# A change to a kernel

A Trainium2 kernel in raw Bass. Each change is traced through the code before it is run; then its result is given, and at the end why.

## The inputs

The reference program's inputs, by name, type and shape:

~~~text
L0_attn_x: float32 [8, 512, 128]
L0_attn_gamma: float32 [128]
L0_attn_beta: float32 [128]
L0_attn_w_ih: float32 [768, 128]
L0_attn_w_hh: float32 [768, 256]
L0_attn_b_ih: float32 [768]
L0_attn_b_hh: float32 [768]
L0_attn_w_out: float32 [128, 256]
L0_attn_b_out: float32 [128]
L0_ffn_gate_W: float32 [8, 128]
L0_ffn_gate_b: float32 [8]
L0_ffn_wi_W: float32 [512, 128]
L0_ffn_wi_b: float32 [512]
L0_ffn_wo_W: float32 [128, 512]
L0_ffn_wo_b: float32 [128]
L0_ffn_lora_A: float32 [8, 4, 128]
L0_ffn_lora_B: float32 [8, 512, 4]
L1_attn_W_in: float32 [1040, 128]
L1_attn_b_in: float32 [1040]
L1_attn_in_ln_w: float32 [128]
L1_attn_in_ln_b: float32 [128]
L1_attn_W_out: float32 [128, 256]
L1_attn_out_ln_w: float32 [128]
L1_attn_out_ln_b: float32 [128]
L1_attn_smear_factor: float32 [16]
L1_attn_log_scale: float32 [16]
L1_ffn_w_gate: int32 [384, 128]
L1_ffn_w_up: int32 [384, 128]
L1_ffn_w_down: int32 [128, 384]
~~~

## The kernel

This version passes the check below. Parts that the changes do not touch are left out, as marked.

~~~python
from contextlib import ExitStack
import concourse.bass as bass
from concourse import mybir
F32 = mybir.dt.float32
BF16 = mybir.dt.bfloat16
FP16 = mybir.dt.float16
I32 = mybir.dt.int32
U32 = mybir.dt.uint32
ALU = mybir.AluOpType
ACT = mybir.ActivationFunctionType
AX = mybir.AxisListType
P = 128
B, S, D = 8, 512, 128
NT = S // P
# ... lines 15 to 36 left out
def build(nc, x_d, gamma_d, beta_d, w_ih_d, w_hh_d, b_ih_d, b_hh_d, w_out_d, b_out_d,
# ... lines 38 to 41 left out
    with top:
        def sb(ctx, name, shape, dt=F32):
            return ctx.enter_context(nc.sbuf_tensor(name, shape, dt))
# ... lines 45 to 48 left out
        half = sb(top, "half", [P, B * NT])
# ... lines 50 to 97 left out
        def token_scales(pool, tmp, step, view, done=0):
            var, tmp, rr, power = view(MV[:, :, 1]), view(tmp[:, :]), view(RR[:, :]), view(half[:, :])
# ... lines 100 to 102 left out
        def row_scales(pool, moments, tmp, scales, step, done):
            n = moments.shape[1]
            power = half[:, 0:2 * n].rearrange("p (n k) -> p n k", k=2)
            pool.tensor_scalar(tmp[:, :, 0], moments[:, :, 1], EPS, None, ALU.add).then_inc(step.sem, 1)
            pool.tensor_scalar(tmp[:, :, 1], moments[:, :, 1], 1.0 + EPS, EPS * EPS, ALU.mult, ALU.add).then_inc(step.sem, 1)
# ... lines 108 to 150 left out
        with ctx:
# ... lines 152 to 190 left out
            block = ctx.enter_context(nc.Block())
            @block.sync
# ... lines 193 to 214 left out
            @block.gpsimd
            def _(pool):
                pool.memset(ident[:, :], 0.0).then_inc(consts.sem, 1)
                pool.memset(half[:, :], -0.5).then_inc(consts.sem, 1)
# ... lines 219 to 238 left out
            @block.tensor
# ... lines 240 to 266 left out
            @block.scalar
            def _(act):
# ... lines 269 to 278 left out
                act.activation(warm[:, :], half[:, 0:1], ACT.Tanh).then_inc(warmed.sem, 1)
# ... lines 280 to 299 left out
            @block.vector
# ... lines 301 to 367 left out
        with ctx:
# ... lines 369 to 542 left out
            block = ctx.enter_context(nc.Block())
            @block.sync
# ... lines 545 to 581 left out
            @block.gpsimd
            def _(pool):
                def scale(u, i):
# ... lines 585 to 588 left out
                    pool.tensor_tensor(r_s[:, :], r_t[:, :], half[:, 0:1], ALU.pow).then_inc(rs[i].sem, 1)
# ... lines 590 to 617 left out
            @block.tensor
# ... lines 619 to 803 left out
            @block.scalar
            def _(act):
                act.activation(warm[:, :], half[:, 0:1], ACT.Tanh).then_inc(warmed.sem, 1)
# ... lines 807 to 883 left out
            @block.vector
# ... lines 885 to 1122 left out
        def layer_norm_scale(eng, mv, rt, rs, step, b, k):
            eng.tensor_tensor(rt[:, :], mv[:, :, 1], eps[:, :], ALU.add).then_inc(step.sem, 1)
            eng.wait_ge(step.sem, step.value(eng, b, k + 1))
            eng.tensor_tensor(rs[:, :], rt[:, :], half[:, 0:NT], ALU.pow).then_inc(step.sem, 1)
# ... lines 1127 to 1136 left out
        with ctx:
# ... lines 1138 to 1246 left out
            block = ctx.enter_context(nc.Block())
# ... lines 1248 to 1299 left out
            @block.sync
            def _(sp):
                def project(b, p):
                    at = slice(b, b + 1) if isinstance(b, int) else bass.ds(b, 1)
                    one = lambda ap: ap.rearrange("o a n -> (o a) n") if len(ap.shape) == 3 else ap.rearrange("o s a n -> (o s) a n")
                    def head_rows(dram, s):
                        return one(dram[at])[s, :, :].rearrange("(h d) n -> d h n", d=DH)
                    for c in range(2):
                        sp.wait_ge(parts.sem, parts.value(sp, b, 4 * (c + 1)))
                        sp.dma_start(one(qd[at])[:, c * P:(c + 1) * P, :].rearrange("s p n -> p s n"),
                                     PQ[:, c, :, :]).then_inc(q_out.sem, 16)
                    sp.wait_ge(kaT.sem, kaT.value(sp, b))
                    sp.dma_start(one(ad[at]), KAT[:, :]).then_inc(a_out.sem, 16)
                    if not (isinstance(b, int) and b < 2):
                        sp.wait_ge(e_ps.sem, sp.snap(b * (NI * NG4) - NI * NG4))
                    sp.wait_ge(q_out.sem, q_out.value(sp, b))
                    for r, part in enumerate((0, 0, 0, 1, 1, 2)):
                        sp.dma_start(QS[r * DH:(r + 1) * DH, p, :, :], head_rows(qd, part)).then_inc(stack_in[p].sem, 16)
                    for c in range(2):
                        sp.wait_ge(parts.sem, parts.value(sp, b, 8 + 4 * (c + 1)))
                        sp.dma_start(one(kd[at])[:, c * P:(c + 1) * P, :].rearrange("s p n -> p s n"),
                                     PK[:, c, :, :]).then_inc(k_out.sem, 16)
                    sp.wait_ge(a_out.sem, a_out.value(sp, b))
                    sp.dma_start(KS[96:KF, p, :, :], one(ad[at]).rearrange("(h r) n -> r h n", r=6)).then_inc(stack_in[p].sem, 16)
                    sp.wait_ge(k_out.sem, k_out.value(sp, b))
                    for r, part in enumerate((0, 1, 2, 0, 1, 0)):
                        sp.dma_start(KS[r * DH:(r + 1) * DH, p, :, :], head_rows(kd, part)).then_inc(stack_in[p].sem, 16)
                sp.wait_ge(ones_set.sem, 1)
                for p in range(2):
                    sp.dma_start(QS[96:KM, p, :, :], onesb[:, :].unsqueeze(1).to_broadcast([KM - 96, HEADS, S])).then_inc(stack_in[p].sem, 16)
                project(0, 0)
                project(1, 1)
                with sp.Fori(1, B // 2) as q:
                    for p in range(2):
                        project(sp.snap(q * 2 + p), p)
            @block.gpsimd
            def _(pool):
                pool.memset(onesb[:, :], 1.0).then_inc(ones_set.sem, 1)
                pool.memset(tri[:, :], 1.0).then_inc(acon.sem, 1)
                pool.memset(ones[:, :], 1.0).then_inc(acon.sem, 1)
                pool.memset(maskU[:, :], 0.0).then_inc(acon.sem, 1)
                pool.memset(maskL[:, :], 0.0).then_inc(acon.sem, 1)
                pool.memset(onesw[:, :], 1.0).then_inc(acon.sem, 1)
                pool.wait_ge(acon.sem, 5)
                pool.wait_ge(aaggr.sem, aaggr.value(pool, 0))
                token_scales(pool, rta, arst.sem, by_sequences(0, 1), 0)
                pool.wait_ge(arst.sem, arst.value(pool, 0))
                pool.memset(VV[:, :, :, :, DH:32], 0.0).then_inc(acon.sem, 1)
                pool.memset(KA[:, :, :, :], 1.0).then_inc(acon.sem, 1)
                pool.memset(QA[:, :, :, :], 1.0).then_inc(acon.sem, 1)
                pool.wait_ge(acon.sem, 8)
                pool.memset(VV[:, :, :, :, DH:DH + 1], 1.0).then_inc(acon.sem, 1)
                pool.affine_select(out=tri[:, :], in_=tri[:, :], compare_op=ALU.is_ge, fill=0.0, base=0,
                                   pattern=[[1, P]], channel_multiplier=-1).then_inc(acon.sem, 1)
                pool.affine_select(out=maskU[:, :], in_=maskU[:, :], compare_op=ALU.is_ge, fill=NEG_BIG, base=0,
                                   pattern=[[-1, P]], channel_multiplier=1).then_inc(acon.sem, 1)
                pool.affine_select(out=maskL[:, :], in_=maskL[:, :], compare_op=ALU.is_ge, fill=NEG_BIG, base=0,
                                   pattern=[[1, P]], channel_multiplier=-1).then_inc(acon.sem, 1)
                pool.wait_ge(acon.sem, 12)
                def scales(b):
                    pool.wait_ge(aaggr.sem, aaggr.value(pool, b))
                    token_scales(pool, rta, arst.sem, by_sequences(b, b + 1), 2 * b)
                    pool.wait_ge(arst.sem, arst.value(pool, b))
                def split(b, i):
                    c = i % 2
                    if i < 2:
                        src, dst = QF, PQ
                        hold(pool, qk.sem, qk.value(pool, b, i + 1))
                        if not (isinstance(b, int) and b == 0):
                            hold(pool, q_out.sem, q_out.before(pool, b))
                    else:
                        src, dst = KK, PK
                        hold(pool, kk2.sem, kk2.value(pool, b, c + 1))
                        if not (isinstance(b, int) and b == 0):
                            hold(pool, k_out.sem, k_out.before(pool, b))
                    pool.tensor_copy(dst[:, c, 0, :], src[:, c, :]).then_inc(parts.sem, 1)
                    pool.wait_ge(parts.sem, parts.value(pool, b, 4 * i + 1))
                    pool.tensor_tensor(RES[:, :], src[:, c, :], dst[:, c, 0, :], ALU.subtract).then_inc(parts.sem, 1)
                    hold(pool, parts.sem, parts.value(pool, b, 4 * i + 2))
                    pool.tensor_copy(dst[:, c, 1, :], RES[:, :]).then_inc(parts.sem, 1)
                    pool.wait_ge(parts.sem, parts.value(pool, b, 4 * i + 3))
# ... lines 1381 to 1387 stand in the diff
                def nothing(*_):
                    pass
                def scale(b, i):
                    _, m, r_t, r_s = sets[i]
                    pool.wait_ge(mv[i].sem, mv[i].value(pool, b))
                    layer_norm_scale(pool, m, r_t, r_s, rs[i], b, 0)
                def output(b, p, i):
                    if i == 10:
# ... lines 1396 to 1409 stand in the diff
                        one = slice(b, b + 1) if isinstance(b, int) else bass.ds(b, 1)
                        x = by_sequence[:, :, one, :].rearrange("p t o d -> p (t o) d")
                        pool.tensor_tensor(x, x, T[:, :, :], ALU.add).then_inc(x3.sem, 1)
                sequences(pool, nothing, nothing, nothing, nothing, nothing, output, nothing, project_qk, nothing)
            @block.tensor
# ... lines 1415 to 1428 stand in the diff
                        p_y = p_a[:, 0:NT * HEADS].rearrange("p (t h) -> p t h", t=NT)
# ... lines 1430 to 1443 stand in the diff
                            pe.wait_ge(qk.sem, qk.value(pe, b, 3))
                            pe.wait_ge(sg.sem, sg.value(pe, b))
                        p_p = p_b[:, 0:NT * HEADS].rearrange("p (t h) -> p t h", t=NT)
                        for k in range(t + 1):
                            last = pe.matmul(p_p[:, t, :], (tri if k == t else ones)[:, :], SG[:, k, :],
# ... lines 1449 to 1455 stand in the diff
                        for t in range(NT):
# ... lines 1457 to 1463 stand in the diff
                            if before is None:
                                pe.wait_ge(ka.sem, ka.value(pe, 2 * b))
                            else:
                                pe.wait_ge(gT.sem, gT.value(pe, before))
                        if t == 1:
                            if before is None:
                                pe.wait_ge(kaT.sem, kaT.value(pe, 2 * b))
                            else:
                                pe.wait_ge(t_kept.sem, t_kept.value(pe, before))
                        if t >= 2:
                            pe.wait_ge(sp_.sem, sp_.value(pe, b, t - 1))
                        bank = PS[:, 7 - t % 2, :]
                        pe.matmul(bank, XT[:, p, t * P:(t + 1) * P], winT[:, 2 * DE:4 * DE], start=True, stop=False)
                        pe.matmul(bank, onesw[:, :], bv3[:, :], start=False, stop=True).then_inc(vp_ps.sem, 1)
                def max_item(b, p, g, it, n):
                    k = NI * g + FIRST[it] + n
                    bank = p_x[:, k % 2, :]
                    w = (NT - it) * P
                    heads = ITEMS[it][n]
                    if not (isinstance(b, int) and b == 0 and k < 2):
                        pe.wait_ge(mx_.sem, mx_.value(pe, b, k - 1))
                    q = slice((NT - 1 - it) * P, (NT - it) * P)
                    for a, i in enumerate(heads):
                        pe.matmul(bank[:, a * w:(a + 1) * w], QS[0:KM, p, 4 * g + i, q], KS[0:KM, p, 4 * g + i, 0:w],
                                  start=(a == 0), stop=False, skip_group_check=True)
                    for a, i in enumerate(heads):
                        last = pe.matmul(bank[:, (a + 1) * w - P:(a + 1) * w], identb[:, :], maskU[:, :],
                                         start=False, stop=True, skip_group_check=True)
                    last.then_inc(s_ps.sem, 1)
                def exp_item(b, p, g, j, n):
                    k = NI * g + FIRST[j] + n
                    bank = p_e[:, k % 2, :]
                    w = (NT - j) * P
                    heads = ITEMS[j][n]
                    if not (isinstance(b, int) and b == 0 and k < 2):
                        pe.wait_ge(ex.sem, ex.value(pe, b, k - 1))
                    for a, i in enumerate(heads):
                        pe.matmul(bank[:, a * w:(a + 1) * w], KS[0:KF, p, 4 * g + i, j * P:(j + 1) * P], QS[0:KF, p, 4 * g + i, j * P:S],
                                  start=(a == 0), stop=False, skip_group_check=True)
                    for a, i in enumerate(heads):
                        last = pe.matmul(bank[:, a * w:a * w + P], identb[:, :], maskL[:, :],
# ... lines 1505 to 1511 stand in the diff
                        for t in range(NT):
                            last = pe.transpose(p_m.bitcast(BF16)[:, t * P:(t + 1) * P], QA[:, t, :, :].rearrange("p i r -> p (i r)"), identb[:, :])
                        last.then_inc(m_ps.sem, 1)
                def stacks(b, p, g):
                    if g == 0:
                        loaded = b * (STACK_DMAS * 8) + (STACK_DMAS * 16 - STACK_DMAS * 8 * p + 16)
                        pe.wait_ge(stack_in[p].sem, loaded if isinstance(b, int) else pe.snap(loaded))
                def maxima(b, p, g, it, n):
                    if it == 0 and n == 0:
                        stacks(b, p, g)
                    max_item(b, p, g, it, n)
                def times_v(b, p, g, j):
                    pe.wait_ge(ex.sem, ex.value(pe, b, NI * g + FIRST[j + 1]))
                    for i in range(4):
                        last = pe.matmul(p_o[32 * i:32 * i + 32, j * P:S], VV[:, p, j, 4 * g + i, :], PT[:, j % 2, i, 0:S - j * P],
                                         start=(j == 0), stop=(j == NT - 1), tile_position=(0, 32 * i), skip_group_check=True)
                    return last
                def item(b, p, g, j, n, ahead):
                    if j == 0:
                        pe.wait_ge(m_in.sem, m_in.value(pe, b, 4 * g + n + 1))
                    if ahead:
                        maxima(*ahead, j, n)
                    exp_item(b, p, g, j, n)
                    if j >= 1 and n == len(ITEMS[j]) - 1:
                        if j == 1:
                            if g == 0:
                                pe.wait_ge(vv.sem, vv.value(pe, b))
                            if not (isinstance(b, int) and b == 0 and g == 0):
                                pe.wait_ge(o_kept.sem, o_kept.value(pe, b, g))
                        times_v(b, p, g, j - 1)
                def values_late(b, p, g, k):
                    if k == 0:
                        times_v(b, p, g, NT - 1).then_inc(o_ps.sem, 1)
                def heads_out(b, p, g, k):
                    if k == 3:
                        pe.wait_ge(o_kept.sem, o_kept.value(pe, b, g + 1))
                        if not (isinstance(b, int) and b == B - 1 and g == NG4 - 1):
                            pe.wait_ge(m_in.sem, m_in.value(pe, b, 4 * (g + 2)))
                        else:
                            pe.wait_ge(on.sem, on.value(pe, b, g))
                        for t in range(NT):
# ... lines 1553 to 1559 stand in the diff
                            after = b + 3 if isinstance(b, int) else pe.snap(b + 3)
                            done = ka if c else kaT
                            pe.wait_ge(done.sem, done.value(pe, after))
                        else:
                            pe.wait_ge(sp_.sem, NT * min(b + 2, B))
                            if b == B - 1:
                                pe.wait_ge(t_kept.sem, t_kept.value(pe, b - 1))
                        for t in range(NT):
# ... lines 1568 to 1574 stand in the diff
                            for c in range(2):
                                last = pe.matmul(p_w[:, t, :], GT[:, c, t * P:(t + 1) * P], waoT[:, c, :], start=(c == 0), stop=(c == 1))
                        if half:
                            last.then_inc(w_ps.sem, 1)
                def nothing(*_):
                    pass
                sequences(pe, item, nothing, values_late, heads_out, rows_of_maxima, output, project_v, project_qk, maxima)
            @block.scalar
            def _(act):
                act.activation(warm[:, :], half[:, 0:1], ACT.Tanh).then_inc(warmed.sem, 1)
# ... lines 1585 to 1594 stand in the diff
                        if c < 2:
                            act.activation(QF[:, c, :], PS[:, 7 - c, :], ACT.Identity, scale=qsc[:, 4 + c:5 + c],
# ... lines 1597 to 1617 stand in the diff
                def nothing(*_):
                    pass
                def item(b, p, g, j, n, ahead):
                    w = (NT - j) * P
                    heads = ITEMS[j][n]
                    k = NI * g + FIRST[j] + n
                    act.wait_ge(e_ps.sem, e_ps.value(act, b, k + 1))
                    act.activation(PT[:, j % 2, heads[0]:heads[-1] + 1, 0:w],
                                   p_e[:, k % 2, 0:len(heads) * w].rearrange("p (a w) -> p a w", w=w),
                                   ACT.Exp).then_inc(ex.sem, 1)
                def values_late(b, p, g, k):
                    if k == 1:
# ... lines 1630 to 1645 stand in the diff
                    dve.bn_stats(STa[:, t, :], X[:, t * B + b, :]).then_inc(astats.sem, 1)
                def moments_out(b):
                    dve.wait_ge(astats.sem, astats.value(dve, b))
                    for t in range(NT):
                        dve.bn_aggr(MV[:, t * B + b, :], STa[:, t, :]).then_inc(aaggr.sem, 1)
                def value_bias():
                    dve.tensor_copy(bvp[:, 0, :], bvpy[:, 0:2 * DE]).then_inc(bv.sem, 1)
                    dve.wait_ge(bv.sem, 1)
                    dve.tensor_tensor(bvr[:, 0, :], bvpy[:, 0:2 * DE], bvp[:, 0, :], ALU.subtract).then_inc(bv.sem, 1)
                    dve.wait_ge(bv.sem, 2)
                    dve.tensor_copy(bvp[:, 1, :], bvr[:, 0, :]).then_inc(bv.sem, 1)
                    dve.wait_ge(bv.sem, 3)
                    dve.tensor_tensor(bvp[:, 2, :], bvr[:, 0, :], bvp[:, 1, :], ALU.subtract).then_inc(bv.sem, 1)
                    dve.wait_ge(bv.sem, 4)
                    dve.tensor_scalar(bvr[:, 0, :], bvp[:, 0, :], ident[:, 0:1], None, ALU.mult).then_inc(bv.sem, 1)
                    dve.wait_ge(bv.sem, 5)
                    dve.scalar_tensor_tensor(bvr[:, 1, :], bvp[:, 1, :], ident[:, 1:2], bvr[:, 0, :], ALU.mult, ALU.add).then_inc(bv.sem, 1)
                    dve.wait_ge(bv.sem, 6)
                    dve.scalar_tensor_tensor(bv3[:, :], bvp[:, 2, :], ident[:, 2:3], bvr[:, 1, :], ALU.mult, ALU.add).then_inc(bv.sem, 2)
                dve.wait_ge(x_back0.sem, x_back0.value(dve, NT - 1))
                for t in range(NT):
                    moments(0, t)
                moments_out(0)
                def project_qk(b, p, i):
                    for pair in {0: (0, 1), 1: (2, 3)}.get(i, ()) and ({0: (0, 1), 1: (2, 3)}[i],):
                        if i == 0:
                            dve.wait_ge(arst.sem, arst.value(dve, b))
                            if not (isinstance(b, int) and b == 0):
                                dve.wait_ge(xnT_ps.sem, xnT_ps.before(dve, b))
                        for t in pair:
                            if isinstance(b, int):
                                at = slice(t * B + b, t * B + b + 1)
                            else:
                                at = bass.ds(dve.snap(b + t * B), 1)
# ... lines 1680 to 1728 stand in the diff
                    k = NI * g + FIRST[it] + n
                    w = (NT - it) * P
                    heads = ITEMS[it][n]
                    dve.wait_ge(s_ps.sem, s_ps.value(dve, b, k + 1))
                    dve.tensor_reduce(MX[:, g % 2, heads[0]:heads[-1] + 1, NT - 1 - it], p_x[:, k % 2, 0:len(heads) * w].rearrange("p (a w) -> p a w", w=w),
                                      AX.X, ALU.max, negate=True).then_inc(mx_.sem, 1)
                def maxima(b, p, g, it, n):
                    reduce_item(b, g, it, n)
                def max_parts(b, p, g, k):
                    part = lambda r: QA[:, :, :, r].rearrange("p t i -> p i t")
                    mx = MX[:, g % 2, :, :]
                    if k == 0:
                        dve.wait_ge(mx_.sem, mx_.value(dve, b, NI * (g + 1)))
                        if not (isinstance(b, int) and b == 0 and g == 0):
                            dve.wait_ge(m_ps.sem, m_ps.value(dve, b, g))
                        dve.tensor_copy(part(3), mx).then_inc(qa.sem, 1)
                    if k == 1:
                        dve.wait_ge(qa.sem, qa.value(dve, b, 5 * g + 1))
                        dve.tensor_tensor(MR[:, :, :], mx, part(3), ALU.subtract).then_inc(qa.sem, 1)
                    if k == 2:
                        dve.wait_ge(qa.sem, qa.value(dve, b, 5 * g + 2))
                        dve.tensor_copy(part(4), MR[:, :, :]).then_inc(qa.sem, 1)
                    if k == 3:
                        dve.wait_ge(qa.sem, qa.value(dve, b, 5 * g + 3))
                        dve.tensor_tensor(part(5), MR[:, :, :], part(4), ALU.subtract).then_inc(qa.sem, 2)
                def nothing(*_):
                    pass
                def item(b, p, g, j, n, ahead):
                    if ahead:
                        maxima(*ahead, j, n)
                def heads_out(b, p, g, k):
                    o4 = p_m.rearrange("p (t h d) -> p t h d", t=NT, h=4)
                    if k == 4:
                        dve.wait_ge(oT_ps.sem, oT_ps.value(dve, b, g + 1))
                        if g == 0 and not (isinstance(b, int) and b < 2):
                            dve.wait_ge(gT.sem, gT.value(dve, b, -2))
                        dve.reciprocal(RS_[:, :, :], o4[:, :, :, DH]).then_inc(rden.sem, 1)
                    if k == 5:
                        dve.wait_ge(rden.sem, rden.value(dve, b, g + 1))
                        dve.tensor_tensor(ON[:, p, :, 4 * g:4 * g + 4, :], o4[:, :, :, 0:DH],
                                          RS_[:, :, :].unsqueeze(3).to_broadcast([P, NT, 4, DH]), ALU.mult).then_inc(on.sem, 1)
                def stats(i, src, b, ts):
                    for t in ts:
                        dve.bn_stats(sets[i][0][:, t, :], src[:, t, :]).then_inc(st[i].sem, 1)
                def aggregate(i, b):
                    s_t, m, _, _ = sets[i]
                    hold(dve, st[i].sem, st[i].value(dve, b))
                    for t in range(NT):
                        dve.bn_aggr(m[:, t, :], s_t[:, t, :]).then_inc(mv[i].sem, 1)
                def normal(i, dst, src, b, ts, done):
                    _, m, _, r_s = sets[i]
                    dve.wait_ge(rs[i].sem, rs[i].value(dve, b))
                    for t in ts:
# ... lines 1782 to 1804 stand in the diff
                    if i == 43:
                        normal(1, T, N1, b, (2, 3), n2)
                sequences(dve, item, max_parts, nothing, heads_out, nothing, output, project_v, project_qk, maxima)
        ctx = ExitStack()
        with ctx:
            XF = sb(ctx, "XF_e", [P, 2, NT, D])
            XH = sb(ctx, "XH_e", [P, 2, S], FP16)
            XL = sb(ctx, "XL_e", [P, 2, S], FP16)
            TG = sb(ctx, "TG", [P, 2, S])
            SGU = sb(ctx, "SGU", [P, 2, S])
            HU = sb(ctx, "HU", [P, 2, NH, S])
            DT = sb(ctx, "DT", [P, S])
            N1 = sb(ctx, "N1_e", [P, 2, NT, D])
            sets = []
            for i in range(2):
                sets.append((sb(ctx, f"ste{i}", [P, NT, 6]), sb(ctx, f"mve{i}", [P, NT, 2]), sb(ctx, f"rt_e{i}", [P, NT]),
                             sb(ctx, f"rs_e{i}", [P, 2, NT]), sb(ctx, f"nb_e{i}", [P, 2, NT])))
            warm = sb(ctx, "warm5", [P, 1])
            p_in = PS[:, 0, :]
            p_gu = PS[:, 1:5, :].rearrange("p (k o) n -> p k o n", o=2)
            p_dn = PS[:, 5, :]
            p_out = PS[:, 6:8, :]
            st = [signal(f"e_stats{i}", NT) for i in range(2)]
            mv = [signal(f"e_moments{i}", NT) for i in range(2)]
            sc = [signal(f"e_scale{i}", 4) for i in range(2)]
            xf = signal("xf_normal", NT)
            xT_ps = signal("xfT_ps_e")
            xh = signal("x_high_ready")
            xl = signal("x_low_ready")
            gu_ps = signal("gate_up_ps", 2 * NH)
            tg = signal("swiglu_tanh_ready", NH)
            sgr = signal("swiglu_gate_ready", NH)
            hu = signal("hidden_ready", NH)
            dn_ps = signal("downT_ps")
            dt = signal("downT_kept")
            out_ps = signal("down_ps")
            n1 = signal("e_n1_ready", NT)
            x4 = signal("x4_ready")
            stored = signal("stored", 16)
            block = ctx.enter_context(nc.Block())
            @block.sync
            def _(sp):
                for b in range(B):
                    sp.wait_ge(x4.sem, b + 1)
                    sp.dma_start(out_d[b].rearrange("(t p) d -> p t d", p=P), by_sequence[:, :, b, :]).then_inc(stored.sem, 16)
                sp.wait_ge(stored.sem, 16 * B)
            @block.gpsimd
            def _(pool):
                def scale(b, i):
                    _, m, r_t, r_s, n_b = sets[i]
                    pool.wait_ge(mv[i].sem, NT * (b + 1))
                    if i == 0:
                        pool.tensor_scalar(r_t[:, :], m[:, :, 1], EPS, XSCALE ** -2, ALU.add, ALU.mult).then_inc(sc[i].sem, 1)
                    else:
                        pool.tensor_scalar(r_t[:, :], m[:, :, 1], EPS, None, ALU.add).then_inc(sc[i].sem, 1)
                    pool.wait_ge(sc[i].sem, 4 * b + 1)
                    pool.tensor_tensor(r_s[:, b % 2, :], r_t[:, :], half[:, 0:NT], ALU.pow).then_inc(sc[i].sem, 1)
                    pool.wait_ge(sc[i].sem, 4 * b + 2)
                    pool.tensor_tensor(r_t[:, :], m[:, :, 0], r_s[:, b % 2, :], ALU.mult).then_inc(sc[i].sem, 1)
                    pool.wait_ge(sc[i].sem, 4 * b + 3)
                    pool.tensor_scalar(n_b[:, b % 2, :], r_t[:, :], -1.0, None, ALU.mult).then_inc(sc[i].sem, 1)
                def add(b):
                    x = by_sequence[:, :, b, :]
                    pool.wait_ge(n1.sem, NT * (b + 1))
                    pool.tensor_tensor(x, x, N1[:, b % 2, :, :], ALU.add).then_inc(x4.sem, 1)
                scale(0, 0)
                scale(1, 0)
                scale(2, 0)
                for i in range(B + 2):
                    if 2 <= i:
                        add(i - 2)
                    if 1 <= i <= B:
                        scale(i - 1, 1)
                    if i + 3 < B:
                        scale(i + 3, 0)
            @block.tensor
            def _(pe):
                def turn_in(b):
                    pe.wait_ge(xf.sem, NT * (b + 1))
                    if b >= 1:
# ... lines 1885 to 1927 left out
            @block.scalar
            def _(act):
                act.activation(warm[:, :], half[:, 0:1], ACT.Tanh).then_inc(warmed.sem, 1)
# ... lines 1931 to 1979 left out
            @block.vector
            def _(dve):
                def moments(b, i, src):
                    s_t, m, _, _, _ = sets[i]
                    if b >= 1:
                        hold(dve, sc[i].sem, 4 * b)
                    for t in range(NT):
                        dve.bn_stats(s_t[:, t, :], src[:, t, :]).then_inc(st[i].sem, 1)
                    hold(dve, st[i].sem, NT * (b + 1))
                    for t in range(NT):
                        dve.bn_aggr(m[:, t, :], s_t[:, t, :]).then_inc(mv[i].sem, 1)
                def moments_out(b):
                    hold(dve, out_ps.sem, b + 1)
                    moments(b, 1, p_out[:, b % 2, :].rearrange("p (t d) -> p t d", t=NT))
# ... lines 1994 to 2008 left out
                moments(0, 0, by_sequence[:, :, 0, :])
                moments(1, 0, by_sequence[:, :, 1, :])
                low(0)
                moments(2, 0, by_sequence[:, :, 2, :])
                for i in range(B + 1):
# ... lines 2014 to 2021 left out
                    if i + 3 < B:
                        moments(i + 3, 0, by_sequence[:, :, i + 3, :])
# ... lines 2024 to 2045 left out
~~~

## The check

Each version is built for the chip and then run in the instruction-level simulator with its race detector on. The run must end, and the outputs must be finite and agree with the reference within bounds. A version can fail by a data race, a semaphore race, a deadlock, NaN or inf, wrong values, a read of memory that it has not written, or a refusal by the build. The simulator fills memory that was never written with NaN and refuses most reads of bytes that still belong to an earlier tile.

## Change 1, to the kernel above

~~~diff
--- before.py
+++ after.py
@@ -1381,7 +1381,7 @@
                     pool.tensor_tensor(dst[:, c, 2, :], RES[:, :], dst[:, c, 1, :], ALU.subtract).then_inc(parts.sem, 1)
                     hold(pool, parts.sem, parts.value(pool, b, 4 * i + 4))
                 def project_qk(b, p, i):
-                    for c in {6: (0,), 8: (1,), 12: (2,), 14: (3,)}.get(i, ()):
+                    for c in {8: (0,), 10: (1,), 14: (2,), 16: (3,)}.get(i, ()):
                         split(b, c)
                     if i == 24 and b + 1 < B:
                         scales(b + 1)
@@ -1396,14 +1396,14 @@
                         pool.wait_ge(on.sem, on.value(pool, b))
                         flat = ON[:, p, :, :, :].rearrange("p t h d -> p (t h d)")
                         pool.tensor_tensor(flat, flat, SP[:, p, :, :].rearrange("p t n -> p (t n)"), ALU.mult).then_inc(gated.sem, 1)
-                    if i == 28:
+                    if i == 32:
                         scale(b, 0)
-                    if i == 33:
+                    if i == 36:
                         pool.wait_ge(n1.sem, n1.value(pool, b))
                         pool.tensor_tensor(N1[:, :, :], N1[:, :, :], olw[:, :].unsqueeze(1).to_broadcast([P, NT, D]), ALU.mult).then_inc(n1w.sem, 1)
                         pool.wait_ge(n1w.sem, n1w.value(pool, b, 1))
                         pool.tensor_tensor(N1[:, :, :], N1[:, :, :], olb[:, :].unsqueeze(1).to_broadcast([P, NT, D]), ALU.add).then_inc(n1w.sem, 1)
-                    if i == 39:
+                    if i == 40:
                         scale(b, 1)
                     if i == 43:
                         hold(pool, n2.sem, n2.value(pool, b))
@@ -1415,14 +1415,14 @@
             def _(pe):
                 def project_qk(b, p, i):
                     first = isinstance(b, int) and b == 0
-                    if i == 2:
+                    if i == 3:
                         if not first:
                             pe.wait_ge(sp_.sem, 3 if isinstance(b, int) and b == 1 else sp_.value(pe, b, -5))
                         pe.wait_ge(xn.sem, xn.value(pe, b))
                         for t in range(NT):
                             last = pe.transpose(p_b[:, t * P:(t + 1) * P], XN[:, t, :], ident[:, :])
                         last.then_inc(xnT_ps.sem, 1)
-                    if i == 4:
+                    if i == 6:
                         if not first:
                             pe.wait_ge(sp_.sem, 4 if isinstance(b, int) and b == 1 else sp_.value(pe, b, -4))
                         pe.wait_ge(xnT.sem, xnT.value(pe, b))
@@ -1430,14 +1430,14 @@
                         for t in range(NT):
                             last = pe.matmul(p_y[:, t, :], XT[:, p, t * P:(t + 1) * P], winT[:, 4 * DE:], start=True, stop=True)
                         last.then_inc(y_ps.sem, 1)
-                    for c in {4: (0,), 6: (1,), 7: (2,), 8: (3,)}.get(i, ()):
+                    for c in {6: (0,), 8: (1,), 9: (2,), 10: (3,)}.get(i, ()):
                         if c == 1:
                             pe.wait_ge(yb.sem, yb.value(pe, b))
                         if c >= 2:
                             pe.wait_ge(qk.sem, qk.value(pe, b, c - 1))
                         pe.matmul(PS[:, 7 - c % 2, :], winT[:, c * P:(c + 1) * P], XT[:, p, :],
                                   start=True, stop=True).then_inc(qk_ps.sem, 1)
-                    for t in {10: (0, 1), 11: (2,), 12: (3,)}.get(i, ()):
+                    for t in {12: (0, 1), 13: (2,), 14: (3,)}.get(i, ()):
                         if t == 0:
                             if first:
                                 pe.wait_ge(acon.sem, 12)
@@ -1449,7 +1449,7 @@
                                              start=(k == 0), stop=(k == t))
                         if t == NT - 1:
                             last.then_inc(pos_ps.sem, 1)
-                    if i == 18:
+                    if i == 21:
                         pe.wait_ge(qk.sem, qk.value(pe, b))
                         pe.wait_ge(ka.sem, ka.value(pe, b))
                         p_k = p_a.bitcast(BF16)[0:HEADS * 6, 0:S]
@@ -1457,7 +1457,7 @@
                             last = pe.transpose(p_k[:, t * P:(t + 1) * P], KA[:, t, :, :].rearrange("p h r -> p (h r)"), identb[:, :])
                         last.then_inc(kaT_ps.sem, 1)
                 def project_v(b, p, i, before):
-                    for t in {24: (0,), 26: (1,), 28: (2,), 30: (3,)}.get(i, ()):
+                    for t in {29: (0,), 31: (1,), 33: (2,), 35: (3,)}.get(i, ()):
                         if t == 0:
                             if b == 0:
                                 pe.wait_ge(bv.sem, 8)
@@ -1505,7 +1505,7 @@
                                          start=False, stop=True, skip_group_check=True)
                     last.then_inc(e_ps.sem, 1)
                 def rows_of_maxima(b, p, g, k, in_use):
-                    if k == 6:
+                    if k == 7:
                         pe.wait_ge(qa.sem, qa.value(pe, b, 5 * (g + 1)))
                         if in_use:
                             pe.wait_ge(on.sem, on.value(pe, in_use[0], in_use[2] + 1))
@@ -1553,7 +1553,7 @@
                             last = pe.transpose(p_m[:, t * P:(t + 1) * P], OT[:, t * P:(t + 1) * P], ident[:, :])
                         last.then_inc(oT_ps.sem, 1)
                 def output(b, p, i):
-                    for c in {17: (1,), 20: (0,)}.get(i, ()):
+                    for c in {21: (1,), 24: (0,)}.get(i, ()):
                         if c == 1:
                             pe.wait_ge(gated.sem, gated.value(pe, b))
                         if not (isinstance(b, int) and b + 3 > B - 1):
@@ -1568,7 +1568,7 @@
                             last = pe.transpose(PS[:, 6 + c, t * P:(t + 1) * P],
                                                 ON[:, p, t, 8 * c:8 * c + 8, :].rearrange("p h d -> p (h d)"), ident[:, :])
                         last.then_inc(gT_ps.sem, 1)
-                    for half in {22: (0,), 23: (1,)}.get(i, ()):
+                    for half in {26: (0,), 27: (1,)}.get(i, ()):
                         pe.wait_ge(gT.sem, gT.value(pe, b))
                         p_w = p_a.rearrange("p (t d) -> p t d", t=NT)
                         for t in (2 * half, 2 * half + 1):
@@ -1585,10 +1585,10 @@
                 act.wait_ge(acon2.sem, 1)
                 def project_qk(b, p, i):
                     first = isinstance(b, int) and b == 0
-                    if i == 3:
+                    if i == 4:
                         act.wait_ge(xnT_ps.sem, xnT_ps.value(act, b))
                         act.activation(XT[:, p, :], p_b, ACT.Identity, scale=ilw[:, 0:1], bias=ilb[:, 0:1]).then_inc(xnT.sem, 1)
-                    for c in {5: (0,), 7: (1,), 8: (2,), 9: (3,)}.get(i, ()):
+                    for c in {7: (0,), 9: (1,), 10: (2,), 11: (3,)}.get(i, ()):
                         if c == 0 and not first:
                             act.wait_ge(parts.sem, parts.before(act, b))
                         act.wait_ge(qk_ps.sem, qk_ps.value(act, b, c + 1))
@@ -1597,21 +1597,20 @@
                                            bias=bqs[:, c:c + 1]).then_inc(qk.sem, 1)
                         else:
                             act.activation(KF_[:, c - 2, :], PS[:, 9 - c, :], ACT.Identity, bias=bqk[:, c:c + 1]).then_inc(qk.sem, 1)
-                    if i == 6:
+                    if i == 8:
                         act.wait_ge(yb.sem, yb.value(act, b))
                         act.activation(SG[:, :, :], YB[:, :, :], ACT.Tanh, scale=0.5).then_inc(th.sem, 1)
-                    if i == 19:
+                    if i == 22:
                         act.wait_ge(kaT_ps.sem, kaT_ps.value(act, b))
                         if not first:
                             act.wait_ge(a_out.sem, a_out.before(act, b))
                         act.activation(KAT[:, :], p_a.bitcast(BF16)[0:HEADS * 6, 0:S], ACT.Copy).then_inc(kaT.sem, 1)
                 def project_v(b, p, i, before):
-                    for t in {25: (0,), 27: (1,), 29: (2,), 31: (3,)}.get(i, ()):
+                    for t in {30: (0,), 32: (1,), 34: (2,), 36: (3,)}.get(i, ()):
                         act.wait_ge(vv.sem, vv.value(act, b, t + 1))
                         act.activation(TH[:, t % 2, :], PS[:, 7 - t % 2, DE:], ACT.Tanh, scale=0.5).then_inc(pth.sem, 1)
                 def rows_of_maxima(b, p, g, k, in_use):
-                    if k >= 7:
-                        i = k - 7
+                    for i in {8: (0,), 9: (1,), 10: (2, 3)}.get(k, ()):
                         act.wait_ge(m_ps.sem, m_ps.value(act, b, g + 1))
                         act.activation(QS[96:KF, p, 4 * g + i, :], p_m.bitcast(BF16)[32 * i:32 * i + 6, 0:S],
                                        ACT.Copy).then_inc(m_in.sem, 1)
@@ -1630,16 +1629,16 @@
                         act.wait_ge(o_ps.sem, o_ps.value(act, b, g + 1))
                         act.activation(OT[:, :], p_o, ACT.Copy).then_inc(o_kept.sem, 1)
                 def output(b, p, i):
-                    for c in {18: (1,), 21: (0,)}.get(i, ()):
+                    for c in {22: (1,), 25: (0,)}.get(i, ()):
                         act.wait_ge(gT_ps.sem, gT_ps.value(act, b, 2 - c))
                         act.activation(GT[:, c, :], PS[:, 6 + c, :], ACT.Copy).then_inc(gT.sem, 1)
-                    if i == 24:
+                    if i == 28:
                         act.wait_ge(w_ps.sem, w_ps.value(act, b))
                         if not (isinstance(b, int) and b == 0):
                             act.wait_ge(x3.sem, x3.before(act, b))
                         act.activation(T[:, :, :], p_a.rearrange("p (t d) -> p t d", t=NT), ACT.Copy).then_inc(t_kept.sem, 1)
                 sequences(act, item, nothing, values_late, nothing, rows_of_maxima, output, project_v, project_qk, nothing)
-            @block.vector
+            block.vector
             def _(dve):
                 dve.tensor_tensor(bqs[:, :], bqk[:, 0:2], qsc[:, 4:6], ALU.mult).then_inc(acon2.sem, 1)
                 def moments(b, t):
@@ -1680,49 +1679,49 @@
                             dve.tensor_scalar(XN[:, t, :], X[:, at, :].rearrange("p o d -> p (o d)"),
                                               MV[:, at, 0:1].rearrange("p o k -> p (o k)"), RR[:, at],
                                               ALU.subtract, ALU.mult).then_inc(xn.sem, 1)
-                    if i == 5:
+                    if i == 7:
                         dve.wait_ge(y_ps.sem, y_ps.value(dve, b))
                         dve.tensor_tensor(YB[:, :, :], p_a[:, 0:NT * HEADS].rearrange("p (t h) -> p t h", t=NT),
                                           bvpy[:, 2 * DE:].unsqueeze(1).to_broadcast([P, NT, HEADS]), ALU.add).then_inc(yb.sem, 1)
-                    if i == 7:
+                    if i == 9:
                         dve.wait_ge(th.sem, th.value(dve, b))
                         dve.tensor_scalar(SG[:, :, :], SG[:, :, :], 0.5, 0.5, ALU.mult, ALU.add).then_inc(sg.sem, 1)
-                    for c in {9: (0,), 11: (1,)}.get(i, ()):
+                    for c in {11: (0,), 13: (1,)}.get(i, ()):
                         dve.wait_ge(qk.sem, qk.value(dve, b, 3 + c))
                         dve.tensor_scalar(KK[:, c, :], KF_[:, c, :], qsc[:, c:c + 1], None, ALU.mult).then_inc(kk1.sem, 1)
-                    for c in {10: (0,), 12: (1,)}.get(i, ()):
+                    for c in {12: (0,), 14: (1,)}.get(i, ()):
                         dve.wait_ge(kk1.sem, kk1.value(dve, b, c + 1))
                         dve.scalar_tensor_tensor(KK[:, c, 1:S], KF_[:, c, 0:S - 1], qsc[:, 2 + c:3 + c], KK[:, c, 1:S],
                                                  ALU.mult, ALU.add).then_inc(kk2.sem, 1)
                     p_p = p_b[:, 0:NT * HEADS].rearrange("p (t h) -> p t h", t=NT)
-                    if b == 0 and i == 13:
+                    if b == 0 and i == 15:
                         value_bias()
-                    if 17 <= i < 17 + NT and b + 1 < B:
-                        if i == 17:
+                    if 20 <= i < 20 + NT and b + 1 < B:
+                        if i == 20:
                             if b == 0:
                                 dve.wait_ge(x_back.sem, x_back.value(dve, NT - 1))
                             dve.wait_ge(aaggr.sem, aaggr.value(dve, b))
-                        moments(b + 1, i - 17)
-                    if i == 22 and b + 1 < B:
+                        moments(b + 1, i - 20)
+                    if i == 24 and b + 1 < B:
                         moments_out(b + 1)
-                    if i == 14:
+                    if i == 17:
                         dve.wait_ge(pos_ps.sem, pos_ps.value(dve, b))
                         dve.tensor_copy(KA[:, :, :, 0], p_p).then_inc(ka.sem, 1)
-                    if i == 15:
+                    if i == 18:
                         dve.wait_ge(ka.sem, ka.value(dve, b, 1))
                         dve.tensor_tensor(PR[:, :, :], p_p, KA[:, :, :, 0], ALU.subtract).then_inc(ka.sem, 1)
-                    if i == 16:
+                    if i == 19:
                         dve.wait_ge(ka.sem, ka.value(dve, b, 2))
                         dve.tensor_copy(KA[:, :, :, 1], PR[:, :, :]).then_inc(ka.sem, 1)
                         dve.wait_ge(ka.sem, ka.value(dve, b, 3))
                         dve.tensor_tensor(KA[:, :, :, 2], PR[:, :, :], KA[:, :, :, 1], ALU.subtract).then_inc(ka.sem, 2)
                 def project_v(b, p, i, before):
-                    for t in {25: (0,), 27: (1,), 29: (2,), 31: (3,)}.get(i, ()):
+                    for t in {30: (0,), 32: (1,), 34: (2,), 36: (3,)}.get(i, ()):
                         if t == 0 and before is not None:
                             dve.wait_ge(gated.sem, gated.value(dve, before))
                         dve.wait_ge(vp_ps.sem, vp_ps.value(dve, b, t + 1))
                         dve.tensor_copy(VV[:, p, t, :, 0:DH], PS[:, 7 - t % 2, 0:DE].rearrange("p (h d) -> p h d", d=DH)).then_inc(vv.sem, 1)
-                    for t in {26: (0,), 28: (1,), 30: (2,), 32: (3,)}.get(i, ()):
+                    for t in {31: (0,), 33: (1,), 35: (2,), 37: (3,)}.get(i, ()):
                         dve.wait_ge(pth.sem, pth.value(dve, b, t + 1))
                         dve.scalar_tensor_tensor(SP[:, p, t, :], TH[:, t % 2, :], 1.0, PS[:, 7 - t % 2, DE:], ALU.add, ALU.mult).then_inc(sp_.sem, 1)
                 def reduce_item(b, g, it, n):
@@ -1782,23 +1781,23 @@
                         dve.tensor_scalar(dst[:, t, :], src[:, t, :], m[:, t, 0:1], r_s[:, t:t + 1],
                                           ALU.subtract, ALU.mult).then_inc(done.sem, 1)
                 def output(b, p, i):
-                    if i == 25:
+                    if i == 29:
                         dve.wait_ge(t_kept.sem, t_kept.value(dve, b))
                         stats(0, T, b, (0, 1))
-                    if i == 26:
+                    if i == 30:
                         stats(0, T, b, (2, 3))
-                    if i == 27:
+                    if i == 31:
                         aggregate(0, b)
-                    if i == 31:
+                    if i == 34:
                         normal(0, N1, T, b, (0, 1), n1)
-                    if i == 32:
+                    if i == 35:
                         normal(0, N1, T, b, (2, 3), n1)
-                    if i == 37:
+                    if i == 38:
                         dve.wait_ge(n1w.sem, n1w.value(dve, b))
                         stats(1, N1, b, (0, 1))
-                    if i == 38:
+                    if i == 39:
                         stats(1, N1, b, (2, 3))
-                    if i == 39:
+                    if i == 40:
                         aggregate(1, b)
                     if i == 42:
                         normal(1, T, N1, b, (0, 1), n2)
~~~

### Trace

**Step 1. The hunks in order.**
- pool `project_qk`: `split` slots go 6/8/12/14 to 8/10/14/16. Touches QF, KK, PQ, PK, RES and `parts`.
- pool `output`: 28 to 32, 33 to 36, 39 to 40. Touches N1, `n1w` and `rs`.
- tensor `project_qk`: 2 to 3, 4 to 6, qk at 6/8/9/10, positions at 12/13/14, KA transposes 18 to 21. Touches p_b, p_a and PS banks 6 and 7.
- tensor `project_v`: 24..30 to 29..35, banks 7 and 6.
- tensor `rows_of_maxima`: k 6 to 7, p_m.
- tensor `output`: transposes 17/20 to 21/24, `w_ps` 22/23 to 26/27, p_a.
- scalar `project_qk` and `project_v`: 3 to 4, qk 7/9/10/11, tanh 8, KAT 22, TH 30..36.
- scalar `rows_of_maxima`: `if k >= 7: i = k - 7` becomes a dict loop `{8: (0,), 9: (1,), 10: (2, 3)}`.
- scalar `output`: 18/21 to 22/25, 24 to 28.
- `@block.vector` becomes `block.vector`.
- vector `project_qk`, `project_v`, `output`: slots shifted to match.

**Step 2. Pool splits against their producers.** Does `split(b, 0)` at 8 come after its input exists? It holds on `qk.value(pool, b, 1)`. The scalar engine produces c=0 at slot 7, then c=1 at 9 (pool 10), c=2 at 10 and c=3 at 11. KK comes from the vector engine at 12 and 14; pool consumes at 14 and 16 behind `kk2`. Consumer slots are no earlier than producer slots, and waits carry the order.

**Step 3. Tensor and vector chain through p_a and p_b.** XN transposes go out at 3; scalar reads p_b at 4; p_y is written at 6 behind `xnT`; vector reads it at 7 and makes `yb`; the c=1 matmul at 8 waits `yb`. Scalar waits `yb` at 8, vector waits `th` at 9. Positions at 12..14 wait `sg`, and vector reads them at 17. The KA transposes at 21 wait the full `ka`, whose last increment is at vector slot 19. No cycle appears in this chain, provided the vector stream exists.

**Step 4. Row maxima.** Is the count of `m_in` kept? Old k = 7, 8, 9, 10 gave i = 0..3. The new map gives 0, 1, then 2 and 3 at k=10, so still four increments per group. `item` waits `m_in.value(pe, b, 4 * g + n + 1)`. The slot k=10 was already reached for i=3 in the old code, if k ran that far; `sequences` is left out, so its range is not visible. `m_ps` is waited before each read. The tensor engine writes p_m at k=7, one slot before scalar reads at 8.

**Step 5. Banks 6 and 7 and p_a, output against projection.** Output's c=1 transposes (bank 7) at 21 wait `ka.value(after)`. That value is reached at vector slot 19. The c=0 transposes at 24 wait `kaT.value(after)`, which scalar gives at 22. The `w_ps` matmuls into p_a at 26 are therefore behind the KAT read of p_a. `project_v` at 29 still has `gT` and, for t=1, `t_kept` waits, given by scalar at 25 and 28. For b ≤ 2 or the tail, the other branches keep their waits. N1 normalised at 34/35, scaled by pool at 36, statistics at 38/39, aggregate at 40, `scale(b, 1)` at 40, `normal(1, ...)` at 42. Each has its semaphore. `moments` now runs at 20..23 and `moments_out` at 24. Pool's `scales(b + 1)` at 24 waits `aaggr` from that same slot. A semaphore wait covers that.

**Step 6. The line `block.vector`.** What does Python do with

`            block.vector`
`            def _(dve):`

Without the `@`, the first line only evaluates an attribute and discards it. The second binds the name `_` to a function. It is legal syntax at the same indentation. In the other engines' form, `@block.scalar` passes the function to the block, and that is what emits its instructions. Here nothing passes it on. Is `_` called further down? The last printed statement inside that function body is `sequences(dve, ...)`, then comes `ctx = ExitStack()` of the final stage. No call of `_` appears, and the later `def _(sp)` rebinds the name. The whole attention stage of the vector engine is therefore absent, among other writes those of `bqs`, `STa`, `MV`, `XN`, `YB`, `KK`, `KA`, `bv3`, `MX`, QA parts, `RS_`, `ON`, `VV`, `SP` and the statistics.

**Step 7. Who waits on those increments, first trip b=0.**
- Scalar: the tanh on `warm` issues, then `act.wait_ge(acon2.sem, 1)`. The only printed increment of `acon2` is `dve.tensor_tensor(bqs[:, :], ...).then_inc(acon2.sem, 1)`, inside the lost function. The value stays 0 against 1.
- Pool: five memsets bring `acon` to 5, `wait_ge(acon.sem, 5)` passes, then `pool.wait_ge(aaggr.sem, aaggr.value(pool, 0))`. `aaggr` is raised only by `dve.bn_aggr(MV...)` in `moments_out`. Pool stops before its `token_scales` call.
- Tensor: at i=3 it reaches `pe.wait_ge(xn.sem, xn.value(pe, b))`; `xn` is raised by the lost `dve.tensor_scalar(XN...)`. It stops.
- Sync: `ones_set` is raised by pool, but the printed order asks for `ones_set`, the QS loads of ones, then `project(0, 0)`, whose `parts.sem` needs pool's `split`, never reached.

All four engines stand on semaphores that nothing raises, already in the first trip.

**Step 8. Could something else be met before the hang?** The lost writer could mean reads of NaN or unwritten memory, but each printed consumer of `bqs`, `XN` or `MV` is behind one of the stopped waits, so none issues. Could the vector queue run ahead into the last stage and read `by_sequence[:, :, 0, :]` in `moments(0, 0, ...)` with no wait? That read has no printed wait on `x3`, so the order must come from how the block ends, which is not printed. If the block ends with a join of the engines, vector is held there; if it did not, the run would still never finish. No operand, shape or size changed, so there is nothing for the build to refuse on the printed lines; a function never registered is not an error in Python.

**Step 9. Weighing.** The slot shifts hold together on the printed lines. The missing decorator is certain on every schedule: scalar waits for `acon2` ≥ 1 and pool for `aaggr` with no writer left. The forecast is a deadlock in the attention stage at its first trip, with a race by vector running ahead as a distant second.

Verdict before the run: it deadlocks (chance of passing: 1 in 100).

### Result

The version deadlocked.

~~~text
DeadlockException: Deadlock detected!
simulate(): machine quiescent with 47 timeline(s) still parked — deadlock:
  core 0 I-38111: parked on SemWait { wait: SyncWait { sync_type: semaphore, id: 193, ant_name: Some("parts_ready"), wait_mode: sem_ge_imm, wait_value: Some(4), wait_reg: None }, receive_overhead_ns: 0 }
  core 0 I-38315: parked on SemWait { wait: SyncWait { sync_type: semaphore, id: 180, ant_name: Some("att_x_aggr"), wait_mode: sem_ge_imm, wait_value: Some(4), wait_reg: None }, receive_overhead_ns: 35 }
  core 0 I-38946: parked on SemWait { wait: SyncWait { sync_type: semaphore, id: 182, ant_name: Some("xn_ready"), wait_mode: sem_ge_imm, wait_value: Some(4), wait_reg: None }, receive_overhead_ns: 29 }
[cut]
~~~

## Trying a fix

Steps 6 and 7 found this: the bare `block.vector` drops the attention vector stream. `att_x_aggr` at 4 is pool's wait and `xn_ready` at 4 tensor's; `parts_ready` at 4 is sync's in `project(0, 0)`, starved by pool. Scalar's `acon2` is not in the uncut message. Registration must return.

~~~diff
--- before.py
+++ after.py
@@ -1639,5 +1639,5 @@
                         act.activation(T[:, :, :], p_a.rearrange("p (t d) -> p t d", t=NT), ACT.Copy).then_inc(t_kept.sem, 1)
                 sequences(act, item, nothing, values_late, nothing, rows_of_maxima, output, project_v, project_qk, nothing)
-            block.vector
+            @block.vector
             def _(dve):
                 dve.tensor_tensor(bqs[:, :], bqk[:, 0:2], qsc[:, 4:6], ALU.mult).then_inc(acon2.sem, 1)
~~~

The decorator hands the function to the block again, so `acon2`, `aaggr` and `xn` regain their writers, and pool's splits can then raise `parts`. Every slot shift stays. The risk is a second fault hidden by the first: `sequences` is left out, so the reach of the new slots and the interleaving of the trips cannot be seen. Printed producers precede their consumers and the four `m_in` increments remain, so a pass is likely. Chance of passing: 91 in 100.

The patched version passed the check.

The run bears out the cause: with the decorator back the program ends and agrees with the reference; the patched version was not run on a chip. The patch cures the fault, adds no wait and gives up nothing of the change. "Printed producers precede their consumers" is too strong: `aggregate(1, b)` and pool's `scale(b, 1)` share slot 40, and `moments_out(b + 1)` and `scales(b + 1)` share 24, ordered by waits. No single retimed hunk was tested alone. "The uncut message" can mean only the part shown: it prints 3 of the 47 parked timelines, so scalar's wait on `acon2` may stand among those cut.

## Why change 1 failed

The deciding rule comes from the code: a wait whose only increments sit in an unregistered function can never be met. Before the change, `@block.vector` handed the attention function to the block, and that alone gave those waits their writers. A chip would hang too, as the Trainium skill's page "Debugging Trainium Hangs" lists unsatisfiable semaphore waits among the causes; not run there.

The trace in hindsight. The forecast was right, and by the real cause. Step 6 decided it, by asking what the bare attribute does and whether anything calls `_` later; step 7 then found the waits left without a writer.

The last sentence of step 7 goes too far: `parts` is raised by pool's `split`, which is registered and never reached, so sync is parked behind pool and not on a semaphore without a writer.

Step 4 left the range of k in `sequences` open, and steps 2, 3 and 5 judge slots while the body of `sequences` is left out. The patched version carries the same slots and passed, so in the simulator those shifts hold together; this says nothing of a chip. Step 8's doubt about vector running ahead is not settled by the message, which in its shown part names no vector wait. The patched version has the same block end, with the missing function restored.

To carry over. In a large retiming diff, check each changed line that is not a slot number, above all a decorator that registers an engine's function. If it is lost, list the semaphores that only that function raises and find the first wait on each.
